# A change to a kernel

A Trainium2 kernel in Tile for eight cores. Each change is traced through the code before it is run; then its result is given, and at the end why.

## The inputs

From the reference program:

~~~python
kernel_name = 'mk_flamingo_gated_d1_seqx_r4_d9bd2f'
~~~

The reference program's inputs, by name, type and shape, before any split over the cores:

~~~text
x: bfloat16 [4, 1024, 256]
ctx_768: bfloat16 [4, 154, 192]
g_xattn: bfloat16 [1]
g_ffn: bfloat16 [1]
L0_xattn_Wq: bfloat16 [256, 1024]
L0_xattn_Wk: bfloat16 [192, 1024]
L0_xattn_Wv: bfloat16 [192, 1024]
L0_xattn_Wo: bfloat16 [1024, 256]
L0_xattn_bo: bfloat16 [256]
L0_ffn_up: bfloat16 [8, 512, 256]
L0_ffn_gate: bfloat16 [8, 512, 256]
L0_ffn_down: bfloat16 [8, 256, 512]
L0_ffn_router: bfloat16 [8, 256]
L0_ffn_w_up_s: bfloat16 [512, 256]
L0_ffn_w_gate_s: bfloat16 [512, 256]
L0_ffn_w_down_s: bfloat16 [256, 512]
~~~

## The kernel

This version passes the check below.

~~~python
import concourse.bass as bass
from concourse import mybir
from concourse.masks import make_identity
F32 = mybir.dt.float32
F16 = mybir.dt.float16
BF = mybir.dt.bfloat16
I32 = mybir.dt.int32
ACT = mybir.ActivationFunctionType
ALU = mybir.AluOpType
AX = mybir.AxisListType
EN = mybir.EngineType
PSUM = bass.MemoryType.PSUM
B4 = ("core_a", "core_b")
ALL = ("core_a", "core_b", "hbm")
NS = 1024
def input_shard_spec():
    return {
        "x": (B4, "hbm", None),
        "ctx_768": (B4, None, None),
        "L0_ffn_up": (ALL, None, None),
        "L0_ffn_gate": (ALL, None, None),
        "L0_ffn_down": (ALL, None, None),
        "L0_ffn_w_up_s": (ALL, None),
        "L0_ffn_w_gate_s": (ALL, None),
        "L0_ffn_w_down_s": (ALL, None),
    }
def kernel(tc, ins, outs):
    with tc.manual_schedule(engines={EN.PE}):
        _body(tc, ins, outs)
def _body(tc, ins, outs):
    nc = tc.nc
    out = outs[0]
    mm = nc.tensor.matmul
    act = nc.scalar.activation
    V = nc.vector
    groups = [list(range(8))]
    sk = dict(skip_group_check=True)
    with (
        tc.tile_pool(name="cst", bufs=1) as cst,
        tc.tile_pool(name="wrk", bufs=2) as wrk,
        tc.tile_pool(name="acc", bufs=1, space=PSUM) as accp,
        tc.tile_pool(name="ps", bufs=6, space=PSUM) as psp,
    ):
        def PS(shape, dt=F32):
            return psp.tile(shape, dt, name="p1")
        att_cm = tc.tile_pool(name="att", bufs=1)
        att = att_cm.__enter__()
        xt = cst.tile([128, 4, 256], BF, name="xt")
        xsrc = ins["x"][0].rearrange("(p t) d -> p t d", t=4)
        nc.sync.dma_start(out=xt[:, 0:2, :], in_=xsrc[:, 0:2, :])
        nc.scalar.dma_start(out=xt[:, 2:4, :], in_=xsrc[:, 2:4, :])
        cm = att.tile([77, 2, 192], BF, name="cm")
        nc.sync.dma_start(out=cm[:], in_=ins["ctx_768"][0].rearrange("(p a) d -> p a d", a=2))
        wk = att.tile([96, 2, 1024], BF, name="wk")
        nc.scalar.dma_start(out=wk[:], in_=ins["L0_xattn_Wk"].rearrange("(k p) n -> p k n", p=96))
        wq = att.tile([128, 2, 1024], BF, name="wq")
        nc.sync.dma_start(out=wq[:], in_=ins["L0_xattn_Wq"].rearrange("(k p) n -> p k n", p=128))
        gld = att.tile([128, 4, 256], BF, name="gld")
        uld = att.tile([128, 4, 256], BF, name="uld")
        dld = att.tile([128, 2, 512], BF, name="dld")
        sgl = att.tile([64, 256], BF, name="sgl")
        sul = att.tile([64, 256], BF, name="sul")
        sdl = att.tile([32, 512], BF, name="sdl")
        wv = att.tile([96, 2, 1024], BF, name="wv")
        nc.sync.dma_start(out=gld[:], in_=ins["L0_ffn_gate"][0].rearrange("(m p) c -> p m c", p=128))
        nc.sync.dma_start(out=uld[:], in_=ins["L0_ffn_up"][0].rearrange("(m p) c -> p m c", p=128))
        nc.sync.dma_start(out=sgl[:], in_=ins["L0_ffn_w_gate_s"][:, :])
        nc.sync.dma_start(out=sul[:], in_=ins["L0_ffn_w_up_s"][:, :])
        nc.sync.dma_start(out=sdl[:], in_=ins["L0_ffn_w_down_s"][:, :])
        nc.sync.dma_start(out=wv[:], in_=ins["L0_xattn_Wv"].rearrange("(k p) n -> p k n", p=96))
        nc.sync.dma_start(out=dld[:], in_=ins["L0_ffn_down"][0].rearrange("(m p) c -> p m c", p=128))
        wo = att.tile([128, 8, 256], BF, name="wo")
        nc.sync.dma_start(out=wo[:], in_=ins["L0_xattn_Wo"].rearrange("(k p) n -> p k n", p=128))
        rt = att.tile([8, 256], BF, name="rt")
        gx = cst.tile([128, 1], BF, name="gx")
        gf = cst.tile([128, 1], BF, name="gf")
        bo = att.tile([1, 256], BF, name="bo")
        nc.scalar.preload_act_table_set("natural_log_exp_and_others")
        eps = cst.tile([128, 1], F32, name="eps")
        V.memset(eps[:], 1e-5)
        warm = att.tile([128, 512], BF, name="warm")
        V.memset(warm[:], 0.0)
        idb = cst.tile([128, 128], BF, name="idb")
        make_identity(nc, idb[:])
        nc.gpsimd.dma_start(out=rt[:], in_=ins["L0_ffn_router"][:, :])
        nc.gpsimd.dma_start(out=gx[:], in_=ins["g_xattn"][:].unsqueeze(0).partition_broadcast(128))
        nc.gpsimd.dma_start(out=gf[:], in_=ins["g_ffn"][:].unsqueeze(0).partition_broadcast(128))
        nc.gpsimd.dma_start(out=bo[:], in_=ins["L0_xattn_bo"][:].unsqueeze(0))
        idh = cst.tile([128, 128], F16, name="idh")
        V.tensor_copy(idh[:], idb[:])
        KR = att.tile([128, 8, 128], F16, name="KR")
        nc.gpsimd.memset(KR[:], 0.0)
        Vm = att.tile([128, 16, 65], F16, name="Vm")
        Vr = att.tile([128, 16, 65], F16, name="Vr")
        nc.gpsimd.memset(Vm[:, :, 64:65], 1.0)
        nc.gpsimd.memset(Vr[:], 0.0)
        for q in range(4):
            nc.gpsimd.memset(Vr[32 * q:32 * q + 26, q::4, 64:65], 1.0)
        def iota_f(shape, pattern, nm, dt=F32, base=0, mult=0):
            t = cst.tile(shape, dt, name=nm)
            nc.gpsimd.iota(t[:], pattern=pattern, base=base, channel_multiplier=mult,
                           allow_small_or_imprecise_dtypes=True)
            return t
        slot_i = iota_f([128, NS], [[1, NS]], "slot_i", F16)
        part_i = iota_f([128, 8], [[128, 8]], "part_i", mult=1)
        wgt_e = iota_f([128, 4, 8], [[0, 4], [-1, 8]], "wgt_e", base=8)
        thr = iota_f([128, 8, 7], [[0, 8], [64, 7]], "thr", base=64)
        doff = iota_f([128, 8], [[-64, 8]], "doff", base=448)
        blk_i = iota_f([1, 8, 8], [[1, 8], [0, 8]], "blk_i")
        e64 = iota_f([1, 32], [[0, 4], [64, 8]], "e64", F16)
        upper = cst.tile([128, 128], F16, name="upper")
        ones = cst.tile([128, 128], F16, name="ones")
        below = cst.tile([128, 8, 8], F32, name="below")
        nc.gpsimd.memset(ones[:], 1.0)
        nc.gpsimd.memset(below[:], 1.0)
        nc.gpsimd.affine_select(out=upper[:], in_=ones[:], pattern=[[1, 128]], compare_op=ALU.is_gt, fill=0.0,
                                base=0, channel_multiplier=-1)
        nc.gpsimd.affine_select(out=below[:], in_=below[:], pattern=[[1, 8], [-1, 8]], compare_op=ALU.is_gt, fill=0.0,
                                base=0, channel_multiplier=0)
        wps = PS([128, 512])
        for i in range(8):
            mm(wps[:], warm[:, 0:128], warm[:], start=True, stop=True)
        def tanh_g(g, nm):
            e = cst.tile([128, 1], F32, name=nm + "e")
            act(e[:], g[:], ACT.Exp, scale=2.0)
            V.tensor_scalar(e[:], e[:], 1.0, None, op0=ALU.add)
            r = cst.tile([128, 1], F32, name=nm + "r")
            V.reciprocal(r[:], e[:])
            t = cst.tile([128, 1], F32, name=nm)
            V.tensor_scalar(t[:], r[:], -2.0, 1.0, op0=ALU.mult, op1=ALU.add)
            return t
        def ln_half(src, dst, h, nm):
            mv = cst.tile([128, 2, 2], F32, name="%smv%d" % (nm, h))
            for i in range(2):
                st = wrk.tile([128, 6], F32, name=nm + "st")
                V.bn_stats(st[:], src[:, 2 * h + i, :])
                V.bn_aggr(mv[:, i, :], st[:])
            ln = cst.tile([128, 2], F32, name="%sln%d" % (nm, h))
            act(ln[:], mv[:, :, 1], ACT.Ln, bias=eps[:])
            rs = cst.tile([128, 2], F32, name="%srs%d" % (nm, h))
            act(rs[:], ln[:], ACT.Exp, scale=-0.5)
            return mv, rs
        def ln_apply(src, dst, h, mv, rs):
            for i in range(2):
                V.tensor_scalar(dst[:, 2 * h + i, :], src[:, 2 * h + i, :], mv[:, i, 0:1], rs[:, i:i + 1],
                                op0=ALU.subtract, op1=ALU.mult)
        xln = att.tile([128, 4, 256], F16, name="xln")
        st1 = [ln_half(xt, xln, h, "l1") for h in range(2)]
        for h in range(2):
            ln_apply(xt, xln, h, *st1[h])
        cT = att.tile([96, 2, 154], BF, name="cT")
        for k in range(2):
            p = PS([96, 2, 78], BF)
            for a in range(2):
                nc.tensor.transpose(p[:, a, 0:77], cm[:, a, 96 * k:96 * k + 96], idb[0:77, 0:77])
            (V.tensor_copy if k == 0 else nc.scalar.copy)(cT[:, k, :].rearrange("p (a j) -> p a j", a=2), p[:, :, 0:77])
        KT = att.tile([128, 8, 128], F16, name="KT")
        for m2 in range(4):
            p = PS([128, 2, 154])
            for i in range(2):
                m = 2 * m2 + i
                for k in range(2):
                    mm(p[:, i, :], wk[:, k, 128 * m:128 * m + 128], cT[:, k, :], start=(i == 0 and k == 0),
                       stop=(i == 1 and k == 1), **sk)
            nc.scalar.copy(KT[:, 2 * m2:2 * m2 + 2, :], p[:, :, 0:128])
            for hb in range(2):
                r = slice(64 * hb, 64 * hb + 64)
                for i in range(2):
                    c = 64 * i + 32 * hb
                    V.tensor_copy(KR[r, 2 * m2 + i, c:c + 26], p[r, i, 128:154])
        xT = att.tile([128, 2, 512], F16, name="xT")
        for k in range(2):
            p = PS([128, 512], F16)
            for t in range(4):
                nc.tensor.transpose(p[:, t * 128:(t + 1) * 128], xln[:, t, k * 128:(k + 1) * 128], idh[:])
            (V.tensor_copy if k == 0 else nc.scalar.copy)(xT[:, k, :], p[:])
        QT = att.tile([128, 8, 512], F16, name="QT")
        O = att.tile([128, 4, 1024], F16, name="O")
        OT = att.tile([128, 8, 512], F16, name="OT")
        rcp = att.tile([128, 16, 4], F32, name="rcp")
        PT = {}
        x2p = accp.tile([128, 4, 256], F32, name="x2p")
        def Q(g):
            for m in (2 * g, 2 * g + 1):
                p = PS([128, 512])
                for k in range(2):
                    mm(p[:], wq[:, k, 128 * m:128 * m + 128], xT[:, k, :], start=k == 0, stop=k == 1)
                V.tensor_copy(QT[:, m, :], p[:])
        def S(g):
            p = PS([128, 512])
            for i in range(2):
                mm(p[:], KR[:, 2 * g + i, :], QT[:, 2 * g + i, :], start=i == 0, stop=i == 1)
            t = wrk.tile([128, 512], BF, name="PTr")
            act(t[:], p[:], ACT.Exp, scale=0.125)
            PT[g] = [t]
            for i in range(2):
                m = 2 * g + i
                ps = [PS([128, 512]) for j in range(2)]
                for j in range(2):
                    mm(ps[j][:], KT[64 * j:64 * j + 64, m, :], QT[64 * j:64 * j + 64, m, :], start=True, stop=True)
                for j in range(2):
                    t = wrk.tile([128, 512], BF, name="PTm%d" % (2 * i + j))
                    act(t[:], ps[j][:], ACT.Exp, scale=0.125)
                    PT[g].append(t)
        def av_one(g, t, rem, mains, r):
            p = PS([128, 4, 65])
            mm(p[:], rem, Vr[:, 4 * g:4 * g + 4, :], start=True, stop=False, **sk)
            for j in range(4):
                mm(p[:, j, :], mains[j], Vm[:, 4 * g + j, :], start=False, stop=j == 3, **sk)
            V.reciprocal(r, p[:, :, 64])
            V.tensor_tensor(O[:, t, 256 * g:256 * g + 256].rearrange("p (h d) -> p h d", d=64), p[:, :, 0:64],
                            r.unsqueeze(2).broadcast_to([128, 4, 64]), op=ALU.mult)
        def AV(g):
            for t in range(4):
                ts = slice(128 * t, 128 * t + 128)
                av_one(g, t, PT[g][0][:, ts], [PT[g][1 + j][:, ts] for j in range(4)], rcp[:, 4 * g + t, :])
        def T(g):
            for m in (2 * g, 2 * g + 1):
                p = PS([128, 512], F16)
                for t in range(4):
                    nc.tensor.transpose(p[:, 128 * t:128 * t + 128], O[:, t, 128 * m:128 * m + 128], idh[:])
                (nc.scalar.copy if m % 2 == 0 or g % 2 == 0 else V.tensor_copy)(OT[:, m, :], p[:])
        def Xin():
            for t in range(4):
                mm(x2p[:, t, :], idb[:], xt[:, t, :], start=t % 2 == 0, stop=False, **sk)
                mm(x2p[:, t, :], ones[0:1, :], bos[:], start=False, stop=False, **sk)
        def Wo(g):
            for t in range(4):
                for m in (2 * g, 2 * g + 1):
                    mm(x2p[:, t, :], OT[:, m, 128 * t:128 * t + 128], wos[:, m, :], start=False, stop=m == 7, **sk)
        def Vproj():
            for n in range(2):
                p = PS([128, 512])
                for k in range(2):
                    mm(p[:], cT[:, k, 0:128], wv[:, k, 512 * n:512 * n + 512], start=k == 0, stop=k == 1)
                (nc.scalar.copy if n == 0 else V.tensor_copy)(
                    Vm[:, 8 * n:8 * n + 8, 0:64], p[:].rearrange("p (h d) -> p h d", d=64))
            p = PS([128, 4, 64])
            wvh = wv[:].rearrange("p k (g q d) -> p k g q d", q=4, d=64)
            for k in range(2):
                for q in range(4):
                    mm(p[32 * q:32 * q + 26, :, :], cT[:, k, 128:154], wvh[:, k, :, q, :], start=k == 0, stop=k == 1,
                       **sk)
            for q in range(4):
                V.tensor_copy(Vr[32 * q:32 * q + 26, q::4, 0:64], p[32 * q:32 * q + 26, :, :])
        mineA = att.tile([128, 2432], BF, name="mineA")
        mineB = att.tile([128, 1024], BF, name="mineB")
        wA = cst.tile([128, 8, 2432], BF, name="wA")
        wB = cst.tile([128, 8, 1024], BF, name="wB")
        res = cst.tile([128, 1024], BF, name="res")
        def trGU():
            for j, w in enumerate((gld, uld)):
                for k in range(2):
                    p = PS([128, 512], BF)
                    for m in range(4):
                        nc.tensor.transpose(p[:, 128 * m:128 * m + 128], w[:, m, 128 * k:128 * k + 128], idb[:])
                    o = (2 * j + k) * 512
                    (V.tensor_copy if j else nc.scalar.copy)(mineA[:, o:o + 512], p[:])
        def trS():
            p = PS([128, 384], BF)
            for j, w in enumerate((sgl, sul)):
                for k in range(2):
                    nc.tensor.transpose(p[:, (2 * j + k) * 64:(2 * j + k) * 64 + 64], w[:, 128 * k:128 * k + 128],
                                        idb[0:64, 0:64])
            for k in range(4):
                nc.tensor.transpose(p[:, 256 + 32 * k:288 + 32 * k], sdl[:, 128 * k:128 * k + 128], idb[0:32, 0:32])
            V.tensor_copy(mineA[:, 2048:2432], p[:])
        def trD():
            for hp in range(2):
                p = PS([128, 512], BF)
                for k in range(2):
                    for c in range(2):
                        nc.tensor.transpose(p[:, (2 * k + c) * 128:(2 * k + c) * 128 + 128],
                                            dld[:, c, 128 * (2 * hp + k):128 * (2 * hp + k) + 128], idb[:])
                (V.tensor_copy if hp else nc.scalar.copy)(mineB[:, 512 * hp:512 * hp + 512], p[:])
        Q(0)
        S(0)
        trGU()
        trS()
        Q(1)
        S(1)
        trD()
        with tc.collective(replica_groups=groups, shared_outs=[wA[:], wB[:]], sems=2) as cc:
            i0 = cc.remote_dma_broadcast_einops(wA[:], mineA[:], remote_sem=cc.sems[0], repeat="R p f -> S p R f")
            i1 = cc.remote_dma_broadcast_einops(wB[:], mineB[:], remote_sem=cc.sems[1], repeat="R p f -> S p R f")
            cc.wait_inc(cc.sems[0], i0, acquire=[wA[:]])
            cc.wait_inc(cc.sems[1], i1, acquire=[wB[:]])
        wS = cst.tile([128, 4, 512], BF, name="wS")
        nc.gpsimd.tensor_copy(wS[:].rearrange("p a (r f) -> p a r f", f=64),
                              wA[:, :, 2048:2304].rearrange("p r (a f) -> p a r f", a=4))
        tgx = tanh_g(gx, "tgx")
        tgf = tanh_g(gf, "tgf")
        wos = att.tile([128, 8, 256], F16, name="wos")
        nc.gpsimd.tensor_scalar(wos[:], wo[:], tgx[:], None, op0=ALU.mult)
        bos = att.tile([1, 256], F16, name="bos")
        nc.gpsimd.tensor_scalar(bos[:], bo[:], tgx[0:1, :], None, op0=ALU.mult)
        rT = cst.tile([128, 2, 8], BF, name="rT")
        Vproj()
        AV(0)
        p = PS([128, 2, 8], BF)
        for k in range(2):
            nc.tensor.transpose(p[:, k, :], rt[:, 128 * k:128 * k + 128], idb[0:8, 0:8])
        V.tensor_copy(rT[:], p[:])
        Q(2)
        S(2)
        T(0)
        AV(1)
        Xin()
        Wo(0)
        Q(3)
        S(3)
        T(1)
        AV(2)
        Wo(1)
        T(2)
        AV(3)
        good = att.tile([128, 64], F32, name="good")
        V.tensor_scalar(good[:], rcp[:].rearrange("p a b -> p (a b)"), 1e30, None, op0=ALU.is_lt)
        goodh = att.tile([128, 64], F16, name="goodh")
        V.scalar_tensor_tensor(goodh[:], rcp[:].rearrange("p a b -> p (a b)"), 1e-30, good[:], op0=ALU.is_gt,
                               op1=ALU.mult)
        Wo(2)
        p = PS([1, 64])
        mm(p[:], ones[:, 0:1], goodh[:], start=True, stop=True)
        ngood = cst.tile([1, 1], F32, name="ngood")
        V.tensor_reduce(ngood[:], p[:], axis=AX.X, op=ALU.add)
        badi = cst.tile([1, 1], I32, name="badi")
        V.tensor_scalar(badi[:], ngood[:], 8191.5, None, op0=ALU.is_lt)
        _, bad = nc.values_load_multi_w_load_instructions(
            badi[0:1, 0:1], engines=[EN.PE, EN.DVE, EN.Activation], min_val=0, max_val=1,
            skip_runtime_bounds_check_because="result of a comparison")
        Prz = att.tile([128, 128], BF, name="Prz")
        nc.gpsimd.memset(Prz[:], 0.0)
        T(3)
        Wo(3)
        with tc.If(bad[0] > 0):
            for g in range(4):
                for t in range(4):
                    ts = slice(128 * t, 128 * t + 128)
                    Pm = wrk.tile([128, 4, 128], BF, name="sPm")
                    for j in range(2):
                        r = slice(64 * j, 64 * j + 64)
                        p = PS([128, 2, 154])
                        for i in range(2):
                            m, c = 2 * g + i, 64 * i + 32 * j
                            mm(p[:, i, 0:128], QT[r, m, ts], KT[r, m, :], start=i == 0, stop=True, **sk)
                            mm(p[:, i, 128:154], QT[r, m, ts], KR[r, m, c:c + 26], start=False, stop=True, **sk)
                        mx = wrk.tile([128, 2], F32, name="smx")
                        V.tensor_reduce(mx[:], p[:], axis=AX.X, op=ALU.max)
                        d = wrk.tile([128, 2, 154], F32, name="sd")
                        V.tensor_tensor(d[:], p[:], mx[:].unsqueeze(2).broadcast_to([128, 2, 154]), op=ALU.subtract)
                        act(Pm[:, j::2, :], d[:, :, 0:128], ACT.Exp, scale=0.125)
                        for i in range(2):
                            c = 64 * i + 32 * j
                            act(Prz[:, c:c + 26], d[:, i, 128:154], ACT.Exp, scale=0.125)
                    p = PS([128, 4, 128], BF)
                    for j in range(4):
                        nc.tensor.transpose(p[:, j, :], Pm[:, j, :], idb[:])
                    pm = wrk.tile([128, 4, 128], BF, name="spm")
                    V.tensor_copy(pm[:], p[:])
                    p = PS([128, 128], BF)
                    nc.tensor.transpose(p[:], Prz[:], idb[:])
                    pr = wrk.tile([128, 128], BF, name="spr")
                    V.tensor_copy(pr[:], p[:])
                    r4 = wrk.tile([128, 4], F32, name="sr4")
                    av_one(g, t, pr[:], [pm[:, j, :] for j in range(4)], r4[:])
            for g in range(4):
                T(g)
            Xin()
            for g in range(4):
                Wo(g)
        xl2 = cst.tile([128, 4, 256], F16, name="xl2")
        x2T = cst.tile([128, 2, 512], F16, name="x2T")
        st2 = [ln_half(x2p, xl2, h, "l2") for h in range(2)]
        for h in range(2):
            ln_apply(x2p, xl2, h, *st2[h])
        dum = cst.tile([128, 2], F32, name="dum")
        act(dum[:], st2[1][1][:], ACT.Silu)
        att_cm.__exit__(None, None, None)
        ffn_cm = tc.tile_pool(name="ffn", bufs=1, reuse_waits="tile")
        ffn = ffn_cm.__enter__()
        og = ffn.tile([128, 8, 1024], BF, name="og")
        lg = PS([128, 4, 8])
        hS = ffn.tile([128, 4, 512], BF, name="hS")
        def tr2(h):
            p = PS([128, 2, 256], F16)
            for k in range(2):
                for i in range(2):
                    nc.tensor.transpose(p[:, k, 128 * i:128 * i + 128], xl2[:, 2 * h + i, 128 * k:128 * k + 128], idh[:])
            (nc.scalar.copy if h == 0 else V.tensor_copy)(x2T[:, :, 256 * h:256 * h + 256], p[:])
            for t in (2 * h, 2 * h + 1):
                for k in range(2):
                    mm(lg[:, t, :], x2T[:, k, 128 * t:128 * t + 128], rT[:, k, :], start=(t == 0 and k == 0),
                       stop=k == 1, **sk)
        pend = []
        def shared_ug(h, m):
            p = PS([128, 2, 256])
            for j in range(2):
                for k in range(2):
                    mm(p[:, j, :], wS[:, 2 * j + k, 128 * m:128 * m + 128], x2T[:, k, 256 * h:256 * h + 256],
                       start=(j == 0 and k == 0), stop=k == 1, **sk)
            sg = wrk.tile([128, 256], BF, name="sgs")
            act(sg[:], p[:, 0, :], ACT.Silu)
            V.scalar_tensor_tensor(hS[:, m, 256 * h:256 * h + 256], sg[:], tgf[:], p[:, 1, :], op0=ALU.mult,
                                   op1=ALU.mult)
        tr2(0)
        shared_ug(0, 0)
        shared_ug(0, 1)
        tr2(1)
        mx = cst.tile([128, 4], F32, name="mx")
        V.tensor_reduce(mx[:], lg[:], axis=AX.X, op=ALU.max)
        key = cst.tile([128, 4, 8], F32, name="key")
        V.tensor_tensor(key[:], lg[:], mx[:].unsqueeze(2).broadcast_to([128, 4, 8]), op=ALU.is_equal)
        V.tensor_tensor(key[:], key[:], wgt_e[:], op=ALU.mult)
        km = cst.tile([128, 4], F32, name="km")
        V.tensor_reduce(km[:], key[:], axis=AX.X, op=ALU.max)
        oh = cst.tile([128, 4, 8], F16, name="oh")
        V.tensor_tensor(oh[:], wgt_e[:], km[:].unsqueeze(2).broadcast_to([128, 4, 8]), op=ALU.is_equal)
        shared_ug(0, 2)
        shared_ug(0, 3)
        rk = PS([128, 3, 32])
        ohf = oh[:].rearrange("p t e -> p (t e)")
        mm(rk[:, 0, :], upper[:], ohf, start=True, stop=False, **sk)
        mm(rk[:, 1, :], upper[:], ohf, start=False, stop=False, **sk)
        mm(rk[:, 1, :], ones[0:1, :], e64[:], start=False, stop=False, **sk)
        for t in range(4):
            mm(rk[:, 2, 0:8], ones[:], oh[:, t, :], start=False, stop=t == 3, **sk)
        for a in range(2):
            for t in range(3):
                for u in range(t + 1, 4):
                    mm(rk[:, a, 8 * u:8 * u + 8], ones[:], oh[:, t, :], start=False, stop=False, **sk)
        gt = cst.tile([128, 8, 7], F32, name="gt")
        V.tensor_tensor(gt[:], rk[:, 2, 0:8].unsqueeze(2).broadcast_to([128, 8, 7]), thr[:], op=ALU.is_gt)
        nblk = cst.tile([128, 8], F32, name="nblk")
        V.tensor_reduce(nblk[:], gt[:], axis=AX.X, op=ALU.add)
        bm = cst.tile([128, 8, 8], F32, name="bm")
        V.tensor_tensor(bm[:], below[:], nblk[:].unsqueeze(1).broadcast_to([128, 8, 8]), op=ALU.mult)
        base = cst.tile([128, 8], F32, name="base")
        V.tensor_reduce(base[:], bm[:], axis=AX.X, op=ALU.add)
        dadd = cst.tile([128, 8], F32, name="dadd")
        V.scalar_tensor_tensor(dadd[:], base[:], 64.0, doff[:], op0=ALU.mult, op1=ALU.add)
        ps4 = cst.tile([128, 4, 8], F32, name="ps4")
        V.scalar_tensor_tensor(ps4[:], rk[:, 0, :].rearrange("p (t e) -> p t e", e=8), 64.0,
                               dadd[:].unsqueeze(1).broadcast_to([128, 4, 8]), op0=ALU.is_ge, op1=ALU.mult)
        V.tensor_tensor(ps4[:], ps4[:], rk[:, 1, :].rearrange("p (t e) -> p t e", e=8), op=ALU.add)
        V.tensor_tensor(ps4[:], ps4[:], oh[:], op=ALU.mult)
        pos = cst.tile([128, 4], F32, name="pos")
        V.tensor_reduce(pos[:], ps4[:], axis=AX.X, op=ALU.add)
        perm = ffn.tile([128, 4, NS], F16, name="perm")
        for t in range(4):
            V.tensor_scalar(perm[:, t, 0:512], slot_i[:, 0:512], pos[:, t:t + 1], None, op0=ALU.is_equal)
        end = cst.tile([1, 8], F32, name="end")
        V.tensor_tensor(end[:], base[0:1, :], nblk[0:1, :], op=ALU.add)
        le = cst.tile([1, 8, 8], F32, name="le")
        V.tensor_tensor(le[:], end[:].unsqueeze(1).broadcast_to([1, 8, 8]), blk_i[:], op=ALU.is_le)
        eid = cst.tile([1, 8], F32, name="eid")
        V.tensor_reduce(eid[:], le[:], axis=AX.X, op=ALU.add)
        reg = cst.tile([1, 9], I32, name="reg")
        V.tensor_scalar(reg[:, 0:8], eid[:], 7.0, None, op0=ALU.min)
        V.tensor_copy(reg[:, 8:9], end[:, 7:8])
        dg = ffn.tile([128, 4, 128], F16, name="dg")
        for t in range(4):
            V.tensor_scalar(dg[:, t, :], idh[:], pos[:, t:t + 1], None, op0=ALU.mult)
        for t in range(4):
            V.tensor_scalar(perm[:, t, 512:1024], slot_i[:, 512:1024], pos[:, t:t + 1], None, op0=ALU.is_equal)
        _, eids = nc.values_load_multi_w_load_instructions(
            reg[0:1, 0:8], engines=[EN.SP, EN.Pool], min_val=0, max_val=7,
            skip_runtime_bounds_check_because="clamped to 0..7 when computed")
        wX = ffn.tile([128, 6, 3072], BF, name="wX")
        def copy_weights(c, eng):
            f = nc.gpsimd.tensor_copy if eng == 0 else nc.sync.dma_start
            f(wX[:, c % 6:c % 6 + 1, 0:2048], wA[:, bass.ds(eids[c], 1), 0:2048])
            f(wX[:, c % 6:c % 6 + 1, 2048:3072], wB[:, bass.ds(eids[c], 1), :])
        for c in range(6):
            copy_weights(c, c % 3)
        for m in range(4):
            shared_ug(1, m)
        xs = ffn.tile([128, 2, NS], F16, name="xs")
        ys = ffn.tile([128, 8, 256], BF, name="ys")
        posr = ffn.tile([128, 512], F16, name="posr")
        permT = ffn.tile([128, 8, 512], BF, name="permT")
        def gather(a, b):
            for k in range(2):
                p = PS([128, b - a])
                for t in range(4):
                    mm(p[:], xl2[:, t, 128 * k:128 * k + 128], perm[:, t, a:b], start=t == 0, stop=t == 3)
                (nc.scalar.copy if k == 0 else V.tensor_copy)(xs[:, k, a:b], p[:])
        def pair_ug(s, w1):
            hs = []
            for i in range(2):
                c = 128 * s + 64 * i
                p = PS([128, 2, 4, 64])
                for j in range(2):
                    for m in range(4):
                        for k in range(2):
                            mm(p[:, j, m, :], w1(i, (2 * j + k) * 512 + 128 * m), xs[:, k, c:c + 64],
                               start=(j == 0 and m == 0 and k == 0), stop=k == 1, **sk)
                sg = wrk.tile([128, 4, 64], BF, name="sg%d" % i)
                act(sg[:], p[:, 0], ACT.Silu)
                hT = wrk.tile([128, 4, 64], BF, name="hT%d" % i)
                V.tensor_tensor(hT[:], sg[:], p[:, 1], op=ALU.mult)
                hs.append(hT)
            return hs
        def pair_down(s, hs, w2):
            p = PS([128, 256])
            for k in range(4):
                for i in range(2):
                    mm(p[64 * i:64 * i + 64, :], hs[i][:, k, :], w2(i, 256 * k), start=k == 0, stop=k == 3, **sk)
            if s % 2:
                V.tensor_scalar(ys[:, s, :], p[:], tgf[:], None, op0=ALU.mult)
            else:
                act(ys[:, s, :], p[:], ACT.Copy, scale=tgf[:])
        def w1(s):
            if s < 4:
                return lambda i, o: wA[:, 2 * s + i, o:o + 128]
            return lambda i, o: wX[:, (2 * s + i - 8) % 6, o:o + 128]
        def w2(s):
            if s < 4:
                return lambda i, o: wB[:, 2 * s + i, o:o + 256]
            return lambda i, o: wX[:, (2 * s + i - 8) % 6, 2048 + o:2048 + o + 256]
        def scatter(s, t):
            mm(x2p[:, t, :], permT[:, s, 128 * t:128 * t + 128], ys[:, s, :], start=False, stop=False, **sk)
        gather(0, 512)
        p = PS([128, 512])
        mm(p[:], ones[:], dg[:].rearrange("p t f -> p (t f)"), start=True, stop=True)
        nc.scalar.copy(posr[:], p[:])
        for s in range(8):
            V.tensor_scalar(permT[:, s, :], posr[:], part_i[:, s:s + 1], None, op0=ALU.is_equal)
        _, nbs = nc.values_load_multi_w_load_instructions(
            reg[0:1, 8:9], engines=[EN.PE, EN.DVE, EN.Activation, EN.SP], min_val=0, max_val=7,
            skip_runtime_bounds_check_because="at most 7 blocks of 64 beyond the first of 512 tokens")
        hs = {}
        hs[0] = pair_ug(0, w1(0))
        for t in range(4):
            for k in range(4):
                mm(x2p[:, t, :], hS[:, k, 128 * t:128 * t + 128], wA[:, :, 2304 + 32 * k:2336 + 32 * k],
                   start=False, stop=False, **sk)
        for s in range(1, 7):
            if s == 2:
                gather(512, 896)
            hs[s] = pair_ug(s, w1(s))
            pair_down(s - 1, hs[s - 1], w2(s - 1))
            if s >= 2:
                for t in range(4):
                    scatter(s - 2, t)
        for t in range(4):
            scatter(5, t)
        with tc.If(nbs[0] > 6):
            copy_weights(6, 1)
            copy_weights(7, 1)
            gather(896, 1024)
            hs[7] = pair_ug(7, w1(7))
            pair_down(7, hs[7], w2(7))
            for t in range(4):
                scatter(7, t)
        pair_down(6, hs[6], w2(6))
        for t in range(4):
            scatter(6, t)
            if t % 2:
                V.tensor_copy(res[:, 256 * t:256 * t + 256], x2p[:, t, :])
            else:
                nc.scalar.copy(res[:, 256 * t:256 * t + 256], x2p[:, t, :])
        with tc.collective(replica_groups=groups, shared_outs=[og[:]], sems=1) as cc:
            i0 = cc.remote_dma_broadcast_einops(og[:], res[:], remote_sem=cc.sems[0], repeat="R p f -> S p R f")
            cc.wait_inc(cc.sems[0], i0, acquire=[og[:]])
        of = out[:, :, :].flatten().rearrange("(r p f) -> p r f", r=8, p=128)
        for h in range(2):
            (nc.sync if h == 0 else nc.scalar).dma_start(out=of[:, 4 * h:4 * h + 4, :], in_=og[:, 4 * h:4 * h + 4, :])
        ffn_cm.__exit__(None, None, None)
~~~

## The check

Each version is built for the chip and then run in the instruction-level simulator with its race detector on. The run must end, and the outputs must be finite and agree with the reference within bounds. A version can fail by a data race, a semaphore race, a deadlock, NaN or inf, wrong values, a read of memory that it has not written, or a refusal by the build. The simulator fills memory that was never written with NaN and refuses most reads of bytes that still belong to an earlier tile. Tile gives a tile its slot at its first write; tiles of one tag take their slots in the order in which the code first writes them, while other ready work may be reordered; a deadlock over slots is found when the kernel is built.

## Change 1, to the kernel above

~~~diff
--- before.py
+++ after.py
@@ -118,7 +118,7 @@
         nc.gpsimd.affine_select(out=below[:], in_=below[:], pattern=[[1, 8], [-1, 8]], compare_op=ALU.is_gt, fill=0.0,
                                 base=0, channel_multiplier=0)
         wps = PS([128, 512])
-        for i in range(8):
+        for i in range(7):
             mm(wps[:], warm[:, 0:128], warm[:], start=True, stop=True)
         def tanh_g(g, nm):
             e = cst.tile([128, 1], F32, name=nm + "e")
@@ -153,21 +153,22 @@
             p = PS([96, 2, 78], BF)
             for a in range(2):
                 nc.tensor.transpose(p[:, a, 0:77], cm[:, a, 96 * k:96 * k + 96], idb[0:77, 0:77])
-            (V.tensor_copy if k == 0 else nc.scalar.copy)(cT[:, k, :].rearrange("p (a j) -> p a j", a=2), p[:, :, 0:77])
+            nc.scalar.copy(cT[:, k, :].rearrange("p (a j) -> p a j", a=2), p[:, :, 0:77])
         KT = att.tile([128, 8, 128], F16, name="KT")
-        for m2 in range(4):
-            p = PS([128, 2, 154])
-            for i in range(2):
-                m = 2 * m2 + i
+        pr = PS([128, 8, 26])
+        for n in range(2):
+            p = PS([128, 4, 128])
+            for i in range(4):
+                m = 4 * n + i
                 for k in range(2):
-                    mm(p[:, i, :], wk[:, k, 128 * m:128 * m + 128], cT[:, k, :], start=(i == 0 and k == 0),
-                       stop=(i == 1 and k == 1), **sk)
-            nc.scalar.copy(KT[:, 2 * m2:2 * m2 + 2, :], p[:, :, 0:128])
-            for hb in range(2):
-                r = slice(64 * hb, 64 * hb + 64)
-                for i in range(2):
-                    c = 64 * i + 32 * hb
-                    V.tensor_copy(KR[r, 2 * m2 + i, c:c + 26], p[r, i, 128:154])
+                    w = wk[:, k, 128 * m:128 * m + 128]
+                    mm(p[:, i, :], w, cT[:, k, 0:128], start=(i == 0 and k == 0), stop=k == 1, **sk)
+                    mm(pr[:, m, :], w, cT[:, k, 128:154], start=(m == 0 and k == 0), stop=k == 1, **sk)
+            nc.scalar.copy(KT[:, 4 * n:4 * n + 4, :], p[:])
+        for hb in range(2):
+            d = KR[64 * hb:64 * hb + 64, :, :]
+            d = bass.AP(d.tensor, d.offset + 32 * hb, [list(d.ap[0]), [256, 4], [192, 2], [1, 26]])
+            V.tensor_copy(d, pr[64 * hb:64 * hb + 64, :, :].rearrange("p (a i) j -> p a i j", i=2))
         xT = att.tile([128, 2, 512], F16, name="xT")
         for k in range(2):
             p = PS([128, 512], F16)
@@ -180,28 +181,27 @@
         rcp = att.tile([128, 16, 4], F32, name="rcp")
         PT = {}
         x2p = accp.tile([128, 4, 256], F32, name="x2p")
-        def Q(g):
-            for m in (2 * g, 2 * g + 1):
-                p = PS([128, 512])
-                for k in range(2):
-                    mm(p[:], wq[:, k, 128 * m:128 * m + 128], xT[:, k, :], start=k == 0, stop=k == 1)
-                V.tensor_copy(QT[:, m, :], p[:])
-        def S(g):
+        def Q(m):
+            p = PS([128, 512])
+            for k in range(2):
+                mm(p[:], wq[:, k, 128 * m:128 * m + 128], xT[:, k, :], start=k == 0, stop=k == 1)
+            (nc.scalar.copy if m in (1, 3) else V.tensor_copy)(QT[:, m, :], p[:])
+        def Sr(g):
             p = PS([128, 512])
             for i in range(2):
                 mm(p[:], KR[:, 2 * g + i, :], QT[:, 2 * g + i, :], start=i == 0, stop=i == 1)
             t = wrk.tile([128, 512], BF, name="PTr")
             act(t[:], p[:], ACT.Exp, scale=0.125)
             PT[g] = [t]
-            for i in range(2):
-                m = 2 * g + i
-                ps = [PS([128, 512]) for j in range(2)]
-                for j in range(2):
-                    mm(ps[j][:], KT[64 * j:64 * j + 64, m, :], QT[64 * j:64 * j + 64, m, :], start=True, stop=True)
-                for j in range(2):
-                    t = wrk.tile([128, 512], BF, name="PTm%d" % (2 * i + j))
-                    act(t[:], ps[j][:], ACT.Exp, scale=0.125)
-                    PT[g].append(t)
+        def Sm(m):
+            g, i = m // 2, m % 2
+            ps = [PS([128, 512]) for j in range(2)]
+            for j in range(2):
+                mm(ps[j][:], KT[64 * j:64 * j + 64, m, :], QT[64 * j:64 * j + 64, m, :], start=True, stop=True)
+            for j in range(2):
+                t = wrk.tile([128, 512], BF, name="PTm%d" % (2 * i + j))
+                act(t[:], ps[j][:], ACT.Exp, scale=0.125)
+                PT[g].append(t)
         def av_one(g, t, rem, mains, r):
             p = PS([128, 4, 65])
             mm(p[:], rem, Vr[:, 4 * g:4 * g + 4, :], start=True, stop=False, **sk)
@@ -210,16 +210,14 @@
             V.reciprocal(r, p[:, :, 64])
             V.tensor_tensor(O[:, t, 256 * g:256 * g + 256].rearrange("p (h d) -> p h d", d=64), p[:, :, 0:64],
                             r.unsqueeze(2).broadcast_to([128, 4, 64]), op=ALU.mult)
-        def AV(g):
+        def AV(g, t):
+            ts = slice(128 * t, 128 * t + 128)
+            av_one(g, t, PT[g][0][:, ts], [PT[g][1 + j][:, ts] for j in range(4)], rcp[:, 4 * g + t, :])
+        def T(m):
+            p = PS([128, 512], F16)
             for t in range(4):
-                ts = slice(128 * t, 128 * t + 128)
-                av_one(g, t, PT[g][0][:, ts], [PT[g][1 + j][:, ts] for j in range(4)], rcp[:, 4 * g + t, :])
-        def T(g):
-            for m in (2 * g, 2 * g + 1):
-                p = PS([128, 512], F16)
-                for t in range(4):
-                    nc.tensor.transpose(p[:, 128 * t:128 * t + 128], O[:, t, 128 * m:128 * m + 128], idh[:])
-                (nc.scalar.copy if m % 2 == 0 or g % 2 == 0 else V.tensor_copy)(OT[:, m, :], p[:])
+                nc.tensor.transpose(p[:, 128 * t:128 * t + 128], O[:, t, 128 * m:128 * m + 128], idh[:])
+            (V.tensor_copy if m == 7 else nc.scalar.copy)(OT[:, m, :], p[:])
         def Xin():
             for t in range(4):
                 mm(x2p[:, t, :], idb[:], xt[:, t, :], start=t % 2 == 0, stop=False, **sk)
@@ -248,14 +246,14 @@
         wA = cst.tile([128, 8, 2432], BF, name="wA")
         wB = cst.tile([128, 8, 1024], BF, name="wB")
         res = cst.tile([128, 1024], BF, name="res")
-        def trGU():
-            for j, w in enumerate((gld, uld)):
-                for k in range(2):
-                    p = PS([128, 512], BF)
-                    for m in range(4):
-                        nc.tensor.transpose(p[:, 128 * m:128 * m + 128], w[:, m, 128 * k:128 * k + 128], idb[:])
-                    o = (2 * j + k) * 512
-                    (V.tensor_copy if j else nc.scalar.copy)(mineA[:, o:o + 512], p[:])
+        def trGU(j):
+            w = (gld, uld)[j]
+            for k in range(2):
+                p = PS([128, 512], BF)
+                for m in range(4):
+                    nc.tensor.transpose(p[:, 128 * m:128 * m + 128], w[:, m, 128 * k:128 * k + 128], idb[:])
+                o = (2 * j + k) * 512
+                (V.tensor_copy if k else nc.scalar.copy)(mineA[:, o:o + 512], p[:])
         def trS():
             p = PS([128, 384], BF)
             for j, w in enumerate((sgl, sul)):
@@ -274,12 +272,15 @@
                                             dld[:, c, 128 * (2 * hp + k):128 * (2 * hp + k) + 128], idb[:])
                 (V.tensor_copy if hp else nc.scalar.copy)(mineB[:, 512 * hp:512 * hp + 512], p[:])
         Q(0)
-        S(0)
-        trGU()
+        Q(1)
+        trGU(0)
+        Sr(0)
+        Sm(0)
+        trGU(1)
+        Sm(1)
         trS()
-        Q(1)
-        S(1)
-        trD()
+        Q(2)
+        Q(3)
         with tc.collective(replica_groups=groups, shared_outs=[wA[:], wB[:]], sems=2) as cc:
             i0 = cc.remote_dma_broadcast_einops(wA[:], mineA[:], remote_sem=cc.sems[0], repeat="R p f -> S p R f")
             i1 = cc.remote_dma_broadcast_einops(wB[:], mineB[:], remote_sem=cc.sems[1], repeat="R p f -> S p R f")
@@ -291,35 +292,44 @@
         tgx = tanh_g(gx, "tgx")
         tgf = tanh_g(gf, "tgf")
         wos = att.tile([128, 8, 256], F16, name="wos")
-        nc.gpsimd.tensor_scalar(wos[:], wo[:], tgx[:], None, op0=ALU.mult)
+        V.tensor_scalar(wos[:], wo[:], tgx[:], None, op0=ALU.mult)
         bos = att.tile([1, 256], F16, name="bos")
         nc.gpsimd.tensor_scalar(bos[:], bo[:], tgx[0:1, :], None, op0=ALU.mult)
         rT = cst.tile([128, 2, 8], BF, name="rT")
         Vproj()
-        AV(0)
+        trD()
         p = PS([128, 2, 8], BF)
         for k in range(2):
             nc.tensor.transpose(p[:, k, :], rt[:, 128 * k:128 * k + 128], idb[0:8, 0:8])
         V.tensor_copy(rT[:], p[:])
-        Q(2)
-        S(2)
-        T(0)
-        AV(1)
-        Xin()
-        Wo(0)
-        Q(3)
-        S(3)
-        T(1)
-        AV(2)
-        Wo(1)
-        T(2)
-        AV(3)
+        for g in range(4):
+            if g < 3:
+                Sr(g + 1)
+            if g:
+                T(2 * g - 2)
+            AV(g, 0)
+            if g < 3:
+                Sm(2 * g + 2)
+            if g:
+                T(2 * g - 1)
+            AV(g, 1)
+            if g < 2:
+                Q(2 * g + 4)
+            if g < 3:
+                Sm(2 * g + 3)
+            AV(g, 2)
+            if g < 2:
+                Q(2 * g + 5)
+            AV(g, 3)
+            if g == 0:
+                Xin()
+            else:
+                Wo(g - 1)
         good = att.tile([128, 64], F32, name="good")
         V.tensor_scalar(good[:], rcp[:].rearrange("p a b -> p (a b)"), 1e30, None, op0=ALU.is_lt)
         goodh = att.tile([128, 64], F16, name="goodh")
         V.scalar_tensor_tensor(goodh[:], rcp[:].rearrange("p a b -> p (a b)"), 1e-30, good[:], op0=ALU.is_gt,
                                op1=ALU.mult)
-        Wo(2)
         p = PS([1, 64])
         mm(p[:], ones[:, 0:1], goodh[:], start=True, stop=True)
         ngood = cst.tile([1, 1], F32, name="ngood")
@@ -331,7 +341,8 @@
             skip_runtime_bounds_check_because="result of a comparison")
         Prz = att.tile([128, 128], BF, name="Prz")
         nc.gpsimd.memset(Prz[:], 0.0)
-        T(3)
+        T(6)
+        T(7)
         Wo(3)
         with tc.If(bad[0] > 0):
             for g in range(4):
@@ -364,8 +375,8 @@
                     V.tensor_copy(pr[:], p[:])
                     r4 = wrk.tile([128, 4], F32, name="sr4")
                     av_one(g, t, pr[:], [pm[:, j, :] for j in range(4)], r4[:])
-            for g in range(4):
-                T(g)
+            for m in range(8):
+                T(m)
             Xin()
             for g in range(4):
                 Wo(g)
~~~

### Trace

1. Hunks in diff order:
 - The warm-up loop runs 7 matmuls into `wps` instead of 8.
 - Both `cT` copies go to ScalarE.
 - The K projection becomes two `p` tiles of [128,4,128] plus one `pr` tile of [128,8,26], all under PSUM tag `p1`. `KR` is filled by two copies through a hand-built access pattern.
 - `Q`, `S`, `AV`, `T` and `trGU` are cut into smaller pieces. `S` becomes `Sr` and `Sm`, and some copies change engine.
 - Before the collective the sequence is now Q(0), Q(1), trGU(0), Sr(0), Sm(0), trGU(1), Sm(1), trS, Q(2), Q(3). `trD()` moves below `Vproj()`.
 - `wos` is computed on VectorE.
 - The attention groups become a loop over g. `T(3)` becomes `T(6)`, `T(7)`, and the rare branch uses `T(m)` for eight m.

2. Warm-up and `cT`. Each warm-up matmul has `start=True, stop=True` and nothing reads `wps`, so the count carries no value. ScalarE may read PSUM and write SBUF, and the shape `p[:, :, 0:77]` into a (2,77) view is unchanged. Closed.

3. PSUM space. `p` is 4*128*4 = 2048 bytes, exactly one bank; `pr` is 8*26*4 = 832 bytes, one bank. Tag `p1` has 6 slots and `x2p` takes 4096 bytes, two banks, giving 8. Could `pr` staying live starve the ring? Live at once are `pr` and two `p` tiles. Their readers, the ScalarE `KT` copy and the VectorE `KR` copies, need no later PE result. The ring moves on.

4. Accumulation bits. Does the single start on `pr` lose sums? At n=0, i=0, k=0, `start=(m == 0 and k == 0)` clears the bank's bits. For m=1, k=0 the 26 columns have clear bits, so that matmul overwrites, and k=1 adds. For m=7 the same holds, and no second start lands on that bank. For `p`, start comes at i=0, k=0 of each n, and `pr` sits in another bank. The Trainium skill's PSUM page gives this as a valid idiom: first_mm only on the first matmul in the bank, with disjoint columns for later groups.

5. Hand-built `KR` pattern. The old target was column c = 64*i + 32*hb of row m = 2a + i, so the element offset is 128*(2a+i) + 64*i + 32*hb = 256a + 192i + 32hb. The new steps are [256,4], [192,2], [1,26] with offset 32*hb, which match. The largest offset is 768 + 192 + 32 + 25 = 1017, below the row of 1024. Dim 0 keeps the partition step, and the later dims stay within the row. The source is `pr` regrouped as (a i) = 8. The GpSimd memset of `KR` is earlier in program order. Closed.

6. Order of the query and score pieces. Sr(0) reads `QT` rows 0 and 1, written by Q(0) and Q(1). Sm(0) and Sm(1) read rows 0 and 1.
 - g=0: Sr(1) and Sm(2), Sm(3) read rows 2 and 3, made by Q(2), Q(3) before the collective; Q(4), Q(5) follow.
 - g=1: Sr(2), Sm(4), Sm(5) read rows 4 and 5, and Q(6), Q(7) follow.
 - g=2: Sr(3), Sm(6), Sm(7) read rows 6 and 7.
 Every reader finds its row.

7. The `PTr` and `PTm` tags have two slots. At g=1, Sr(2) takes the slot of group 0, whose last reader AV(0,3) is earlier on PE. At g=2, Sm(6) reuses a slot of group 1, also finished. No cycle over slots forms.

8. Transposes and output projection. At g=1, T(0) and T(1) read `O` columns 0..255, written by all of AV(0,*). Wo(0) then reads `OT` rows 0 and 1. At g=3, T(4), T(5) precede Wo(2). T(6), T(7) precede Wo(3), whose m=7 carries the stop. Xin starts the `x2p` banks at g=0, before Wo(0). `wos` on VectorE has SBUF operands and a [128,1] scalar, which is legal. Closed.

9. `mineA`. The collective reads all 2432 columns. trGU(0) with k=0,1 writes 0..511 and 512..1023, trGU(1) writes 1024..2047, and trS writes 2048..2431. All are ahead of the collective in the code. Complete.

10. `mineB`. Who writes it before `i1 = cc.remote_dma_broadcast_einops(wB[:], mineB[:], ...)`? The only writer is `(V.tensor_copy if hp else nc.scalar.copy)(mineB[:, 512 * hp:512 * hp + 512], p[:])` inside `trD`. The old code called `trD()` right before the collective. The new code calls it after `Vproj()`, past the close of the collective. No other line names `mineB`; no memset or DMA fills it.

11. Could scheduling lift trD ahead of the broadcast? Dependencies follow code order: the broadcast reads first, so the two trD copies become writes that follow that read. trD's transposes also sit after Vproj in the fixed PE order. The broadcast therefore takes 128 x 1024 BF elements that nobody has written, on every schedule.

12. Use of those bytes. `wB` feeds `w2` for s<4 and columns 2048..3071 of `wX`, hence every `pair_down`. Had the read gone through, NaN would reach `ys` and `x2p`. The read itself comes first. Since a tile receives its slot at its first write, `mineB` has not even a settled slot when the broadcast names it; whether the builder or the simulator speaks first is not in the printed lines.

13. Weighing. The K projection, access pattern, slots and loop order all hold. The one fault is certain: the second broadcast reads `mineB` ahead of its only writer. It should be met as a read of never-written memory, with a build stop over the unplaced tile, or NaN, as less likely forms.

Verdict before the run: it reads memory that it has not written, or goes out of bounds (chance of passing: 3 in 100).

### Result

The version read memory that it had not written, or went out of bounds.

~~~text
concourse.bass_interp.WorkerFailure: Worker process crashed during simulation: 1 (exit code 1), 3 (exit code 1)
Worker 1 raised RuntimeError: Attempt to read data for sbuf tensor mineB_290 (id: 58) accessed memory that's uninitialized
(The other workers' errors are in this exception's `raised`, and on stderr.)
~~~

## Trying a fix

Step 10 found it: `mineB_290 (id: 58)` is `mineB`, read uninitialized by the `i1` broadcast; workers 1 and 3 crashed. The moved `trD()` call is the fault. It must precede the shared collective; placing it after `Q(3)` keeps the new order of every other piece.

~~~diff
--- before.py
+++ after.py
@@ -282,4 +282,5 @@
         Q(2)
         Q(3)
+        trD()
         with tc.collective(replica_groups=groups, shared_outs=[wA[:], wB[:]], sems=2) as cc:
             i0 = cc.remote_dma_broadcast_einops(wA[:], mineA[:], remote_sem=cc.sems[0], repeat="R p f -> S p R f")
@@ -298,5 +299,4 @@
         rT = cst.tile([128, 2, 8], BF, name="rT")
         Vproj()
-        trD()
         p = PS([128, 2, 8], BF)
         for k in range(2):
~~~

Both halves of `mineB`, columns 0..511 and 512..1023, are now written before the broadcast in code order, so its read waits for them. `trD` needs only `dld`, `idb` and two PSUM tiles whose copies depend on no later matmul, so the six-slot ring still moves. The remaining risk is a fault hidden in the regrouped attention loop, since the first run ended at this read; the traced row, slot and accumulation order makes that small. Chance of passing: 88 in 100.

The patched version passed the check.

The pass confirms that the read of `mineB` was the fault and that no second one that the check can find lay behind it; the patched version was not run on a chip. The patch cures it, giving up the move of `trD()` below the collective. "It must precede the shared collective" is too strong: it must precede the broadcast that reads `mineB`. A second collective for `wB` below `trD()` is another place, untried.

## Why change 1 failed

Dependencies follow code order, so a write that stands below a broadcast cannot feed it, and here the broadcast's read of bytes never written was refused. The order rule is the one step 11 uses; the refusal is in the stated check and the message. Before the change, `trD()` directly above the collective protected these lines.

A chip would be harmed: whatever bytes lay there would be pushed into every core's `wB`, which every `pair_down` uses, directly or through `wX` (not run).

The trace in hindsight. The forecast was right, and for the right cause: steps 10 and 11 decided it.

Step 7 is right: `Sm(6)` belongs to group 3, which with two slots per tag takes the slot of group 1, and at g=2 it comes after every AV(1,*). Step 6 is loose at "follow": `Q(4)` stands before `Sm(3)` and `Q(6)` before `Sm(5)`, but every reader still finds its row.

Step 8 is right too: at g=3 both T(4) and T(5) stand before Wo(2).

The result settles step 12's open doubt: the simulator, not the build, spoke first. The pass of the patched version agrees with steps 3 to 9, whose lines it keeps.

To carry over. When a change moves a write that fills the source of a collective's broadcast, or moves the broadcast, check that every element that the broadcast reads still has a writer above it in code order.
